# A change to a kernel

A Trainium2 kernel in Tile. Each change is traced through the code before it is run; then its result is given, and at the end why.

## The kernel

This version passes the check below. Lines that stand in the diff are not repeated here, as marked.

~~~python
from contextlib import ExitStack
import concourse.bass as bass
import concourse.tile as tile
from concourse import mybir
from concourse._compat import with_exitstack
F32 = mybir.dt.float32
AF = mybir.ActivationFunctionType
ALU = mybir.AluOpType
PSUM = bass.MemoryType.PSUM
NL = 4
C = 64
K = 3
EPS = 1e-8
SCALE = 1.0 / float((C * K**2) ** 0.5)
BLUR2 = [x / 32.0 for x in (1.0, 6.0, 15.0, 20.0, 15.0, 6.0, 1.0)]
@with_exitstack
def kernel_body(
    ctx: ExitStack,
# ... lines 19 to 37 stand in the diff
    H = L // 2
    HB = B // 2
# ... lines 40 to 192 stand in the diff
                    src = wd[c if r == 0 else 1 - c]
                    nc.tensor.matmul(
                        ps[cols, r, k * C : (k + K) * C],
                        woi[rows, 2, k, :],
                        src[rows, :],
                        start=(k == 0),
                        stop=(k == K - 1),
                        skip_group_check=True,
                    )
        st = []
        for r in range(2):
            t = s_pool.tile([P, 5, C], F32, tag="S", name=f"S{q}_{r}")
            nc.scalar.activation(
                t.rearrange("c a o -> c (a o)"),
                ps[:, r, : 5 * C],
                AF.Copy,
                scale=tB[:, q, r : r + 1],
# ... lines 210 to 218 stand in the diff
            else:
                a, lo, m = slice(1, 4, 2), (e + 3) // 2, 2
            for r, rows in enumerate(HALF):
                for c, cols in enumerate(HALF):
                    src = st[c if r == 0 else 1 - c]
                    nc.tensor.matmul(
                        ps[cols, r, lo * C : (lo + m) * C],
                        E[rows, e + 2, :],
                        src[rows, a, :],
                        start=(n == 0),
                        stop=(n == 8),
                        skip_group_check=True,
                    )
        rt = []
        for r in range(2):
            t = r_pool.tile([P, 7, C], F32, tag="R", name=f"R{q}_{r}")
            nc.scalar.activation(
                t.rearrange("c t o -> c (t o)"), ps[:, r, : 7 * C], AF.Copy, scale=tC[:, q, r : r + 1]
# ... lines 237 to 245 stand in the diff
                wf_pool.tile([P, 3, 2, K * C], F32, tag="H", name=f"H{q}"),
            )
        W, H_ = Wq[q]
        for i, cl in enumerate(classes):
            for k in range(K):
                gs = [g for g in range(K) if 0 <= 3 * g + cl - k <= 6]
                lo, hi = 3 * gs[0] + cl - k, 3 * gs[-1] + cl - k + 1
                for r, rows in enumerate(HALF):
                    for c, cols in enumerate(HALF):
                        nc.tensor.matmul(
                            ps[cols, r, (K * i + gs[0]) * C : (K * i + gs[-1] + 1) * C],
                            woi[rows, 0, k, :],
                            rt[c][rows, lo:hi:3, :],
                            start=(k == 0),
                            stop=(k == K - 1),
                            skip_group_check=True,
                        )
        for i, cl in enumerate(classes):
            for r in range(2):
                nc.scalar.activation(
                    W[:, r, cl].rearrange("c g o -> c (g o)"),
                    ps[:, r, K * i * C : K * (i + 1) * C],
# ... lines 268 to 337 stand in the diff
                for c, cols in enumerate(HALF):
                    nc.tensor.matmul(
                        ps[r][cols, : HB * n].rearrange("c (b j) -> c b j", j=n),
                        wio[rows, 0, k, :],
                        Xs0[c][rows, :, k : k + n],
                        start=(k == 0),
                        stop=(k == K - 1),
                    )
# ... lines 346 to 357 stand in the diff
                    odd = part if c == 0 else 1 - part
                    tap = 2 * i + odd
                    col = 2 - i + (c + part if c else 0)
                    nc.tensor.matmul(
                        ps[r][cols, : HB * n].rearrange("c (b j) -> c b j", j=n),
                        g1[rows, tap, :],
                        Ye[c][rows, :, col : col + n],
                        start=(i == 0),
                        stop=(i == K - 1),
                    )
        for h in range(2):
            bs = slice(h * HB, (h + 1) * HB)
            v = ps[h][:, : HB * n].rearrange("c (b j) -> c b j", j=n)
            dst = Ue[h][:, :, 1 + part : 10 : 2]
            nc.vector.tensor_tensor(dst, v, spread(a1[:, bs], n), op=ALU.mult)
    def ends1_bias():
        for h in range(2):
            bs = slice(h * HB, (h + 1) * HB)
            dst = Ue[h][:, :, 1:10]
            nc.vector.scalar_tensor_tensor(
                dst, spread(b1s[:, bs], 9), 2.0, dst, op0=ALU.mult, op1=ALU.add
            )
            for rows, col in ((T, 1), (Bo, 9)):
                dst = Ue[h][rows, :, col]
                nc.vector.scalar_tensor_tensor(
                    dst, b1s[rows, bs], -0.25, dst, op0=ALU.mult, op1=ALU.add
# ... lines 384 to 390 stand in the diff
                    nc.tensor.matmul(
                        ps[r][cols, : HB * n].rearrange("c (b j) -> c b j", j=n),
                        wio[rows, 2, k, :],
                        Ue[c][rows, :, k + r : k + r + n],
                        start=(k == 0),
                        stop=(k == K - 1),
                    )
        for s in range(2):
            v = ps[s][:, : HB * n].rearrange("c (b j) -> c b j", j=n)
# ... lines 400 to 406 stand in the diff
                    lo = i + 2 * c
                    nc.tensor.matmul(
                        ps[r][cols, : HB * n].rearrange("c (b j) -> c b j", j=n),
                        g3[rows, i, :],
                        Ve[c][rows, :, lo : lo + 2 * n - 1 : 2],
                        start=(i == 0),
                        stop=(i == 5),
                    )
        for h in range(2):
            bs = slice(h * HB, (h + 1) * HB)
            v = ps[h][:, : HB * n].rearrange("c (b j) -> c b j", j=n)
            nc.vector.tensor_tensor(Oe[:, bs], v, spread(dm[:, 3, bs], n), op=ALU.mult)
        nc.vector.scalar_tensor_tensor(
            Oe[T], Oe[T], bb[T, 3:4], Xe[T, :, 1:4], op0=ALU.add, op1=ALU.add
        )
# ... lines 422 to 588 stand in the diff
    from concourse.bass_utils import run_bass_kernel_spmd
    x, cond, wts, bs, mw, mb = (
        np.asarray(a)
# ... lines 592 to 608 stand in the diff
    for name, a in ins.items():
        a = np.ascontiguousarray(a)
        arrays[f"in_{name}"] = a
        args.append(
            nc.dram_tensor(f"in_{name}", a.shape, mybir.dt.from_np(a.dtype), kind="ExternalInput").ap()
        )
    args.append(nc.dram_tensor("out_0", x.shape, F32, kind="ExternalOutput").ap())
    with tile.TileContext(nc) as tc:
        kernel_body(tc, *args)
    r = run_bass_kernel_spmd(nc, [arrays], core_ids=[0])
    return r.results[0]["out_0"]
~~~

## The check

Each version is built for the chip and then run in the instruction-level simulator with its race detector on. The run must end, and the outputs must be finite and agree with the reference within bounds. A version can fail by a data race, a semaphore race, a deadlock, NaN or inf, wrong values, a read of memory that it has not written, or a refusal by the build. The simulator fills memory that was never written with NaN and refuses most reads of bytes that still belong to an earlier tile. Tile gives a tile its slot at its first write; tiles of one tag take their slots in the order in which the code first writes them, while other ready work may be reordered; a deadlock over slots is found when the kernel is built.

## Change 1, to the kernel above

~~~diff
--- before.py
+++ after.py
@@ -19,19 +19,13 @@
     tc: tile.TileContext,
     x: bass.AP,
     x_ends: bass.AP,
-    style_t: bass.AP,
-    w_io: bass.AP,
-    w_oi: bass.AP,
-    w1_rev: bass.AP,
-    bias_t: bass.AP,
-    mw_t: bass.AP,
-    mb_t: bass.AP,
-    ident: bass.AP,
+    params_s: bass.AP,
+    params_io: bass.AP,
+    params_oi: bass.AP,
     out: bass.AP,
 ):
     nc = tc.nc
     B, _, L = x.shape
-    S = style_t.shape[0]
     P = 128
     NP = B // 2
     NQ = B // 4
@@ -40,153 +34,132 @@
     NT = 9
     T, Bo = slice(0, C), slice(C, P)
     HALF = (T, Bo)
+    nc_v, nc_a, nc_g = nc.vector, nc.scalar, nc.gpsimd
+    ctx.enter_context(tc.manual_schedule())
     const = ctx.enter_context(tc.tile_pool(name="const", bufs=1))
     setup = ctx.enter_context(tc.tile_pool(name="setup", bufs=2))
     wd_pool = ctx.enter_context(tc.tile_pool(name="wd_pool", bufs=4))
     s_pool = ctx.enter_context(tc.tile_pool(name="s_pool", bufs=4))
     r_pool = ctx.enter_context(tc.tile_pool(name="r_pool", bufs=4))
     wf_pool = ctx.enter_context(tc.tile_pool(name="wf_pool", bufs=3))
-    tpool = ctx.enter_context(tc.tile_pool(name="tpool", bufs=3))
+    tpool = ctx.enter_context(tc.tile_pool(name="tpool", bufs=4))
     mpool = ctx.enter_context(tc.tile_pool(name="mpool", bufs=2))
     gpool = ctx.enter_context(tc.tile_pool(name="gpool", bufs=2))
     opool = ctx.enter_context(tc.tile_pool(name="opool", bufs=4))
     ps_conv = ctx.enter_context(tc.tile_pool(name="ps_conv", bufs=2, space=PSUM))
     ps_w = ctx.enter_context(tc.tile_pool(name="ps_w", bufs=1, space=PSUM))
     ps_y = ctx.enter_context(tc.tile_pool(name="ps_y", bufs=1, space=PSUM))
-    styT = const.tile([S, B], F32, name="styT")
-    nc.sync.dma_start(styT, style_t)
-    mwT = const.tile([S, NL, 2, C], F32, name="mwT")
-    mb = const.tile([P, NL], F32, name="mb")
-    bb = const.tile([P, NL], F32, name="bb")
-    wio = const.tile([P, NL, K, C], F32, name="wio")
-    woi = const.tile([P, NL, K, C], F32, name="woi")
-    w1r = const.tile([P, K, C], F32, name="w1r")
-    idn = const.tile([P, C], F32, name="idn")
-    for h, rows in enumerate(HALF):
-        nc.scalar.dma_start(mwT[:, :, h, :], mw_t)
-        nc.scalar.dma_start(wio[rows], w_io)
-        nc.sync.dma_start(mb[rows], mb_t)
-        nc.sync.dma_start(bb[rows], bias_t)
-    for h, rows in enumerate(HALF):
-        nc.scalar.dma_start(woi[rows], w_oi)
-        nc.scalar.dma_start(w1r[rows], w1_rev)
-        nc.scalar.dma_start(idn[rows], ident)
+    NM = NL * 2 * C
+    par_s = const.tile([P, NM + B + 2 * NL], F32, name="par_s")
+    par_io = const.tile([P, (NL + 1) * K * C], F32, name="par_io")
+    par_oi = const.tile([P, NL * K * C + C], F32, name="par_oi")
+    nc.sync.dma_start(par_s, params_s)
+    nc.scalar.dma_start(par_io, params_io)
+    nc.sync.dma_start(par_oi, params_oi)
+    mwT = par_s[:, :NM].rearrange("s (l c) -> s l c", l=NL)
+    styT = par_s[:, NM : NM + B]
+    mb = par_s[:, NM + B : NM + B + NL]
+    bb = par_s[:, NM + B + NL :]
+    wio = par_io[:, : NL * K * C].rearrange("i (l k o) -> i l k o", l=NL, k=K)
+    w1r = par_io[:, NL * K * C :].rearrange("i (k o) -> i k o", k=K)
+    woi = par_oi[:, : NL * K * C].rearrange("o (l k i) -> o l k i", l=NL, k=K)
+    idn = par_oi[:, NL * K * C :]
     NX = 6
     Xs = [const.tile([P, L + 4], F32, name=f"X{i}") for i in range(NX)]
     def load(p):
-        src = x[2 * p : 2 * p + 2].rearrange("s c l -> (s c) l")
-        nc.sync.dma_start(Xs[p % NX][:, 1 : L + 1], src)
+        if p < NP:
+            src = x[2 * p : 2 * p + 2].rearrange("s c l -> (s c) l")
+            nc.sync.dma_start(Xs[p % NX][:, 1 : L + 1], src)
+    one = const.tile([P, 1], F32, name="one")
+    E = const.tile([P, NT, C], F32, name="E")
+    nc_v.memset(one, 1.0)
+    nc_v.memset(E, 0.0)
+    nc_a.activation(one, one, AF.Sqrt)
+    for X in Xs:
+        nc_g.memset(X[:, 0:1], 0.0)
+        nc_g.memset(X[:, L + 1 : L + 4], 0.0)
+    for p in range(NX):
+        load(p)
     Xe = const.tile([P, B, 8], F32, name="Xe")
-    nc.gpsimd.memset(Xe[T, :, 0:1], 0.0)
-    nc.gpsimd.memset(Xe[Bo, :, 7:8], 0.0)
-    nc.sync.dma_start(Xe[T, :, 1:8], x_ends[0])
-    nc.sync.dma_start(Xe[Bo, :, 0:7], x_ends[1])
-    for X in Xs:
-        nc.gpsimd.memset(X[:, 0:1], 0.0)
-        nc.gpsimd.memset(X[:, L + 1 : L + 4], 0.0)
-    for p in range(4):
-        load(p)
     def unit(pool, name):
         return pool.tile([P, 2, 512], F32, tag="u", name=name)
-    def wps(name):
-        return unit(ps_conv, name)[:, 0, :]
-    def two(name):
-        u = unit(ps_conv, name)
-        return [u[:, 0, :], u[:, 1, :]]
+    ORDER = (2, 3, 1, 0)
     sc = const.tile([P, NL, B], F32, name="sc")
+    ssq = const.tile([P, NL, B], F32, name="ssq")
+    var = const.tile([P, NL, B], F32, name="var")
     dm = const.tile([P, NL, B], F32, name="dm")
-    for l in range(NL):
-        pt = wps(f"ps_s{l}")
-        nc.tensor.matmul(
-            pt[:, :B], mwT[:, l].rearrange("s h c -> s (h c)"), styT, start=True, stop=True
-        )
-        nc.vector.tensor_scalar(
-            sc[:, l, :], pt[:, :B], mb[:, l : l + 1], SCALE, op0=ALU.add, op1=ALU.mult
-        )
     wsq = const.tile([P, NL, K, C], F32, name="wsq")
-    nc.vector.tensor_mul(wsq, wio, wio)
-    q2 = const.tile([P, NL, 2, C], F32, name="q2")
-    nc.vector.tensor_add(q2[:, :, 0, :], wsq[:, :, 0, :], wsq[:, :, 1, :])
-    nc.vector.tensor_add(q2[:, :, 0, :], q2[:, :, 0, :], wsq[:, :, 2, :])
-    nc.vector.tensor_copy(q2[:, :, 1, :], q2[:, :, 0, :])
-    ssq = const.tile([P, NL, B], F32, name="ssq")
-    nc.vector.tensor_mul(ssq, sc, sc)
-    var = const.tile([P, NL, B], F32, name="var")
-    for l in range(NL):
-        pt = wps(f"ps_d{l}")
-        nc.tensor.matmul(
-            pt[:, :B],
-            q2[:, l].rearrange("i h o -> i (h o)"),
-            ssq[:, l, :],
-            start=True,
-            stop=True,
-        )
-        nc.vector.tensor_scalar(var[:, l, :], pt[:, :B], 0.5, EPS, op0=ALU.mult, op1=ALU.add)
-    nc.scalar.activation(dm, var, AF.Sqrt)
-    nc.vector.reciprocal(dm, dm)
+    mbs = const.tile([P, NL], F32, name="mbs")
+    nc_v.tensor_scalar_mul(mbs, mb, SCALE)
+    ps = unit(ps_conv, "psM")
+    for l in ORDER:
+        nc.tensor.matmul(ps[:, 0, l * B : (l + 1) * B], mwT[:, l], styT, start=True, stop=True)
+    for l in ORDER:
+        v = ps[:, 0, l * B : (l + 1) * B]
+        nc_a.activation(ssq[:, l, :], v, AF.Square, bias=mbs[:, l : l + 1], scale=SCALE)
+        nc_v.tensor_scalar(sc[:, l, :], v, mb[:, l : l + 1], SCALE, op0=ALU.add, op1=ALU.mult)
+    psV = unit(ps_conv, "psV")
+    for l in ORDER:
+        nc_a.activation(wsq[:, l], wio[:, l], AF.Square)
+        for k in range(K):
+            for cols in HALF:
+                nc.tensor.matmul(
+                    psV[cols, 0, l * B : (l + 1) * B],
+                    wsq[T, l, k, :],
+                    ssq[T, l, :],
+                    start=(k == 0),
+                    stop=(k == K - 1),
+                )
+    def table(name, src, two, mul=None, scale=None):
+        t = const.tile([P, NQ, 2], F32, name=name)
+        for rows, sel in zip(HALF, two):
+            sel = sel if isinstance(sel, tuple) else (sel,)
+            n = 2 // len(sel)
+            for i, s in enumerate(sel):
+                v, m = (
+                    z if z is None else z.rearrange("c (q s) -> c q s", s=4)[rows, :, s]
+                    for z in (src, mul)
+                )
+                dst = t[rows, :, n * i : n * (i + 1)]
+                if mul is None:
+                    nc_v.tensor_scalar(dst, v, 1.0 if scale is None else scale, None, op0=ALU.mult)
+                else:
+                    nc_v.tensor_mul(dst, v, m)
+        return t
+    def blur(i, j):
+        for b in range(i, j):
+            dst = E[:, b : b + K, :]
+            nc_v.scalar_tensor_tensor(dst, w1r, BLUR2[b], dst, op0=ALU.mult, op1=ALU.add)
     nw = const.tile([P, NL, B], F32, name="nw")
-    nc.vector.tensor_mul(nw, dm, dm)
-    nc.vector.tensor_mul(nw, nw, var)
-    nc.vector.tensor_scalar(nw, nw, -0.5, 1.5, op0=ALU.mult, op1=ALU.add)
-    nc.vector.tensor_mul(dm, dm, nw)
-    Da = const.tile([P, B], F32, name="Da")
-    Db = const.tile([P, B], F32, name="Db")
-    Dc = const.tile([P, B], F32, name="Dc")
-    nc.vector.tensor_mul(Da, sc[:, 3, :], dm[:, 2, :])
-    nc.vector.tensor_mul(Db, sc[:, 2, :], sc[:, 1, :])
-    nc.vector.tensor_mul(Dc, dm[:, 1, :], dm[:, 0, :])
-    def table(name, src, pairs):
-        t = const.tile([P, NQ, 2], F32, name=name)
-        v = src.rearrange("c (q s) -> c q s", s=4)
-        for j, two in enumerate(pairs):
-            for rows, s in zip(HALF, two):
-                nc.gpsimd.tensor_copy(t[rows, :, j], v[rows, :, s])
-        return t
-    tA = table("tA", Da, ((0, 1), (3, 2)))
-    tD = table("tD", dm[:, 3, :], ((0, 1), (3, 2)))
-    tB = table("tB", Db, ((0, 3), (2, 1)))
-    tC = table("tC", Dc, ((0, 2), (1, 3)))
-    t0 = table("t0", sc[:, 0, :], ((0, 1), (2, 3)))
-    t0h = const.tile([P, NQ, 2], F32, name="t0h")
-    nc.gpsimd.tensor_scalar_mul(t0h, t0, 0.5)
-    ones = const.tile([P, P], F32, name="ones")
-    nc.gpsimd.memset(ones, 0.0)
-    nc.gpsimd.memset(ones[T, :C], 1.0)
-    nc.gpsimd.memset(ones[Bo, C:], 1.0)
-    D3 = {}
-    def spread_d3(i):
-        n = 8
-        dg = setup.tile([P, n, C], F32, tag="dg", name=f"dg{i}")
-        d = tD.rearrange("c q j -> c (q j)")[:, n * i : n * (i + 1)]
-        nc.vector.tensor_tensor(
-            dg,
-            idn[:, None, :].to_broadcast([P, n, C]),
-            d[:, :, None].to_broadcast([P, n, C]),
-            op=ALU.mult,
-        )
-        ps = unit(ps_w, f"psD{i}")[:, 0, :]
-        nc.tensor.matmul(ps, ones, dg.rearrange("c n o -> c (n o)"), start=True, stop=True)
-        D3[i] = setup.tile([P, n, C], F32, tag="D3", name=f"D3_{i}")
-        nc.scalar.copy(D3[i].rearrange("c n o -> c (n o)"), ps)
-    E = const.tile([P, NT, C], F32, name="E")
-    nc.vector.memset(E, 0.0)
-    for b, f in enumerate(BLUR2):
-        dst = E[:, b : b + K, :]
-        nc.vector.scalar_tensor_tensor(dst, w1r, f, dst, op0=ALU.mult, op1=ALU.add)
+    def demod(ls):
+        v, y, n = var[:, ls], dm[:, ls], nw[:, ls]
+        src = psV[:, 0, :].rearrange("c (l b) -> c l b", l=NL)[:, ls]
+        nc_v.tensor_scalar(v, src, EPS, None, op0=ALU.add)
+        nc_a.activation(n, v, AF.Sqrt)
+        nc_v.reciprocal(y, n)
+        nc_v.tensor_mul(n, y, v)
+        nc_v.scalar_tensor_tensor(n, n, -0.5, y, op0=ALU.mult, op1=ALU.mult)
+        nc_v.scalar_tensor_tensor(y, n, 1.5, y, op0=ALU.add, op1=ALU.mult)
+    blur(0, 4)
+    demod(slice(2, 3))
+    ALT, DOWN = slice(0, 4, 2), (slice(3, 4), slice(1, 2))
+    tA = table("tA", sc[:, 3, :], (slice(0, 4, 3), slice(1, 3)), mul=dm[:, 2, :])
+    tB = table("tB", sc[:, 2, :], (ALT, DOWN), mul=sc[:, 1, :])
     w3 = wio[:, 3]
     Wq = {}
     chain = {}
-    def stage1(q):
+    def scale3(q):
         wd = []
         for j in range(2):
-            t = wd_pool.tile([P, K, C], F32, tag="wd", name=f"wd{q}_{j}")
-            n = 2 * (q % 4) + j
-            d3 = D3[q // 4][:, n : n + 1, :].to_broadcast([P, K, C])
-            nc.vector.scalar_tensor_tensor(
-                t, w3, tA[:, q, j : j + 1], d3, op0=ALU.mult, op1=ALU.mult
-            )
-            wd.append(t.rearrange("c k o -> c (k o)"))
-        ps = unit(ps_w, f"psS{q}")
+            t = wd_pool.tile([P, K * C], F32, tag="wd", name=f"wd{q}_{j}")
+            nc_a.activation(
+                t, w3.rearrange("c k o -> c (k o)"), AF.Copy, scale=tA[:, q, j : j + 1]
+            )
+            wd.append(t)
+        chain[q] = wd
+    def stage1(q, pool=None):
+        wd = chain[q]
+        ps = unit(pool or ps_w, f"psS{q}")
         for k in range(K):
             for r, rows in enumerate(HALF):
                 for c, cols in enumerate(HALF):
@@ -210,9 +183,9 @@
             )
             st.append(t)
         chain[q] = st
-    def stage2(q):
+    def stage2(q, pool=None):
         st = chain[q]
-        ps = unit(ps_w, f"psR{q}")
+        ps = unit(pool or ps_w, f"psR{q}")
         for n, e in enumerate((-2, -1, 0, 1, 2, 3, 4, 5, 6)):
             if e % 2 == 0:
                 a, lo, m = slice(0, 5, 2), e // 2 + 1, 3
@@ -237,9 +210,9 @@
             )
             rt.append(t)
         chain[q] = rt
-    def stage3(q, classes):
+    def stage3(q, classes, pool=None):
         rt = chain[q]
-        ps = unit(ps_w, f"psW{q}_{classes[0]}")
+        ps = unit(pool or ps_w, f"psW{q}_{classes[0]}")
         if q not in Wq:
             Wq[q] = (
                 wf_pool.tile([P, 2, K, K, C], F32, tag="Wf", name=f"Wf{q}"),
@@ -268,70 +241,183 @@
                     AF.Copy,
                     scale=(t0h if cl == 0 else t0)[:, q, r : r + 1],
                 )
-        if 1 in classes:
-            b1 = W[:, :, 1, 1, :]
-            nc.vector.tensor_add(b1, b1, idn[:, None, :].to_broadcast([P, 2, C]))
-        if 2 in classes:
-            chain.pop(q)
-            a, b, c = (W[:, :, cl].rearrange("c r g o -> c r (g o)") for cl in range(3))
-            h1, h2, h3 = (H_[:, i] for i in range(3))
-            nc.vector.scalar_tensor_tensor(h2, a, 2.0, c, op0=ALU.mult, op1=ALU.add)
-            nc.vector.tensor_add(h1, h2, b)
-            nc.vector.scalar_tensor_tensor(h3, c, 3.0, h2, op0=ALU.mult, op1=ALU.add)
-            nc.vector.tensor_sub(h2, h2, b)
-            nc.vector.scalar_tensor_tensor(h3, b, 2.0, h3, op0=ALU.mult, op1=ALU.add)
-    def even(name, src):
-        t = const.tile([P, HB], F32, name=name)
-        nc.gpsimd.tensor_copy(t[T], src[T, :HB])
-        nc.gpsimd.tensor_copy(t[Bo], src[Bo, HB:])
-        return t
-    a1 = const.tile([P, B], F32, name="a1")
-    b1s = const.tile([P, B], F32, name="b1s")
-    c0f = const.tile([P, B], F32, name="c0f")
-    c2f = const.tile([P, B], F32, name="c2f")
-    nc.gpsimd.tensor_copy(a1, Db)
-    nc.gpsimd.tensor_scalar_mul(b1s, sc[:, 2, :], bb[:, 1:2])
-    nc.gpsimd.tensor_scalar_mul(c0f, dm[:, 1, :], bb[:, 0:1])
-    nc.gpsimd.tensor_scalar_mul(c2f, sc[:, 3, :], bb[:, 2:3])
-    a0, c0 = even("a0", Dc), even("c0", c0f)
-    a2, c2 = even("a2", Da), even("c2", c2f)
-    def blurred(src, k1, k3, name):
-        lo = setup.tile([P, K, C], F32, tag="lo", name=f"lo_{name}")
-        hi = setup.tile([P, K, C], F32, tag="hi", name=f"hi_{name}")
-        nc.gpsimd.tensor_scalar_mul(lo, src, k1)
-        nc.gpsimd.tensor_scalar_mul(hi, src, k3)
-        g = const.tile([P, 6, C], F32, name=f"g_{name}")
-        nc.gpsimd.tensor_copy(g[:, 0, :], lo[:, 0, :])
-        nc.gpsimd.tensor_add(g[:, 1, :], hi[:, 0, :], lo[:, 1, :])
-        nc.gpsimd.tensor_add(g[:, 2, :], hi[:, 0, :], hi[:, 1, :])
-        nc.gpsimd.tensor_add(g[:, 2, :], g[:, 2, :], lo[:, 2, :])
-        nc.gpsimd.tensor_add(g[:, 3, :], hi[:, 1, :], hi[:, 2, :])
-        nc.gpsimd.tensor_add(g[:, 3, :], g[:, 3, :], lo[:, 0, :])
-        nc.gpsimd.tensor_add(g[:, 4, :], hi[:, 2, :], lo[:, 1, :])
-        nc.gpsimd.tensor_copy(g[:, 5, :], lo[:, 2, :])
-        return g
-    g1 = blurred(woi[:, 1], 0.25, 0.75, "up")
-    g3 = blurred(wio[:, 3], 0.125, 0.375, "down")
+    def residual(q):
+        b1 = Wq[q][0]
+        for r in range(2):
+            v = b1[:, r, 1, 1, :]
+            nc_v.scalar_tensor_tensor(v, idn, t3[:, q, r : r + 1], v, op0=ALU.mult, op1=ALU.add)
+    def combine(q):
+        W, H_ = Wq[q]
+        chain.pop(q)
+        a, b, c = (W[:, :, cl].rearrange("c r g o -> c r (g o)") for cl in range(3))
+        h1, h2, h3 = (H_[:, i] for i in range(3))
+        nc_v.scalar_tensor_tensor(h2, a, 2.0, c, op0=ALU.mult, op1=ALU.add)
+        nc_v.tensor_add(h1, h2, b)
+        nc_v.scalar_tensor_tensor(h3, c, 3.0, h2, op0=ALU.mult, op1=ALU.add)
+        nc_v.tensor_sub(h2, h2, b)
+        nc_v.scalar_tensor_tensor(h3, b, 2.0, h3, op0=ALU.mult, op1=ALU.add)
+    NB = 170
+    NJ = 2 * NB + 2
+    HO = 3 * NB
+    Ts = {}
+    Gs = {}
+    part = {}
+    SLOT = {0: 0, 4: 1, 1: 2, 2: 3, 3: 4}
+    Y = ps_y.tile([P, 2, 512], F32, name="Y")
+    def first_group():
+        for s, rows in enumerate(HALF):
+            for cols in HALF:
+                nc.tensor.matmul(
+                    Y[cols, s, :], idn[rows, :], Xs[0][rows, :512], start=True, stop=True
+                )
+    Yv = Y[:, :, : 3 * NB].rearrange("c s (i j) -> c s i j", i=3)
+    def at(buf, i):
+        return buf[:, i : i + 3 * NJ - 2 : 3]
+    def pre1(p):
+        if p >= NP:
+            return
+        X = Xs[p % NX]
+        Ts[p] = t = tpool.tile([P, 5, NJ], F32, tag="T", name=f"T{p}")
+        Gs[p] = g = gpool.tile([P, 3 * NJ + 1], F32, tag="G", name=f"G{p}")
+        n = 3 * NJ + 1
+        nc_v.scalar_tensor_tensor(
+            g, X[:, :n], -2.0, X[:, 1 : n + 1], op0=ALU.mult, op1=ALU.add
+        )
+        nc_g.tensor_add(t[:, 2], at(g, 2), at(g, 1))
+        nc_g.tensor_sub(t[:, 3], at(g, 2), at(g, 1))
+    def pre2(p):
+        if p >= NP:
+            return
+        X, t, g = Xs[p % NX], Ts[p], Gs.pop(p)
+        def both(i):
+            v = at(g, i)
+            return bass.AP(v.tensor, v.offset, [list(v.ap[0]), [1, 2], [3, NJ]])
+        nc_v.tensor_sub(t[:, 4], at(X, 3), at(X, 1))
+        nc_v.tensor_sub(t[:, 0:2], both(2), both(0))
+        load(p + NX)
+    def product(p, m, ps):
+        W, H_ = Wq[p // 2]
+        r0 = p % 2
+        for g in range(3):
+            for s, rows in enumerate(HALF):
+                for h, cols in enumerate(HALF):
+                    if m in (0, 4):
+                        w = W[rows, r0, m // 2, g, :]
+                    else:
+                        w = H_[rows, m - 1, r0, g * C : (g + 1) * C]
+                    j = NB * h + g
+                    nc.tensor.matmul(
+                        ps[cols, s, :],
+                        w,
+                        Ts[p][rows, SLOT[m], j : j + NB],
+                        start=(g == 0 and m not in (0, 4)),
+                        stop=(g == 2),
+                        skip_group_check=True,
+                    )
+    def m_tile(tag, p, shape=(2, NB)):
+        return mpool.tile([P, *shape], F32, tag=tag, name=f"{tag}_{p}")
+    def convA(p, between=None):
+        if p >= NP:
+            if between:
+                between()
+            return
+        ps = unit(ps_conv, f"psA{p}")
+        m = [ps[:, :, i * NB : (i + 1) * NB] for i in range(3)]
+        product(p, 1, m[0])
+        product(p, 2, m[1])
+        if between:
+            between()
+        product(p, 3, m[2])
+        m1 = m_tile("m1", p)
+        m3 = m_tile("m3", p, (2, 2, NB))
+        nc_a.activation(m1, m[0], AF.Copy, scale=-0.5)
+        nc_a.activation(m3[:, :, 0, :], m[2], AF.Copy, scale=1.0 / 6.0)
+        nc_a.activation(m3[:, :, 1, :], m[2], AF.Copy, scale=4.0 / 6.0)
+        part[p] = (m1, m[1], m3)
+    def seed(p):
+        if p >= NP:
+            return
+        m1, m2, m3 = part.pop(p)
+        u, v = m_tile("u", p), m_tile("v", p)
+        nc_v.scalar_tensor_tensor(u, m2, -1.0 / 6.0, m1, op0=ALU.mult, op1=ALU.add)
+        nc_v.scalar_tensor_tensor(v, m2, 1.0 / 6.0, m1, op0=ALU.mult, op1=ALU.add)
+        nc_v.tensor_add(Yv[:, :, 0::2, :], u[:, :, None, :].to_broadcast([P, 2, 2, NB]), m3)
+        nc_v.scalar_tensor_tensor(
+            Yv[:, :, 1, :], m3[:, :, 0, :], 2.0, v, op0=ALU.mult, op1=ALU.add
+        )
+    def convB(p):
+        product(p, 0, Yv[:, :, 0, :])
+        product(p, 4, Yv[:, :, 2, :])
+        Ts.pop(p)
+        o = opool.tile([P, 2, HO], F32, tag="o", name=f"o{p}")
+        for s in range(2):
+            b = 2 * p + s
+            nc_a.activation(
+                o[:, s, :].rearrange("c (j i) -> c i j", i=3),
+                Yv[:, s],
+                AF.Identity,
+                bias=oc[:, b : b + 1],
+                scale=dm[:, 3, b : b + 1],
+            )
+        for h, rows in enumerate(HALF):
+            dst = out[2 * p : 2 * p + 2, :, 3 + HO * h : 3 + HO * (h + 1)]
+            nc.sync.dma_start(dst.rearrange("s c l -> c s l"), o[rows])
+    def two(name):
+        u = unit(ps_w, name)
+        return [u[:, 0, :], u[:, 1, :]]
+    Xm = const.tile([P, B, 8], F32, name="Xm")
+    Xs0 = [Xm[:, :HB], Xm[:, HB:]]
+    a1, b1s, c0f, c2f, Da = (
+        const.tile([P, B], F32, name=n) for n in ("a1", "b1s", "c0f", "c2f", "Da")
+    )
+    a0, c0, a2, c2 = (const.tile([P, HB], F32, name=n) for n in ("a0", "c0", "a2", "c2"))
+    g1 = const.tile([P, 6, C], F32, name="g1")
+    g3 = const.tile([P, 6, C], F32, name="g3")
     Ye = [const.tile([P, HB, 8], F32, name=f"Ye{s}") for s in range(2)]
     Ue = [const.tile([P, HB, 11], F32, name=f"Ue{s}") for s in range(2)]
     Ve = [const.tile([P, HB, 12], F32, name=f"Ve{s}") for s in range(2)]
     Oe = const.tile([P, B, 3], F32, name="Oe")
-    for t in Ye:
-        nc.gpsimd.memset(t[:, :, 0:1], 0.0)
-        nc.gpsimd.memset(t[:, :, 7:8], 0.0)
-    for t in Ue:
-        nc.gpsimd.memset(t[:, :, 0:1], 0.0)
-        nc.gpsimd.memset(t[:, :, 10:11], 0.0)
-    for t in Ve:
-        nc.gpsimd.memset(t[:, :, 0:2], 0.0)
-        nc.gpsimd.memset(t[:, :, 10:12], 0.0)
+    def vectors():
+        nc_v.tensor_mul(a1, sc[:, 2, :], sc[:, 1, :])
+        nc_v.tensor_mul(Da, sc[:, 3, :], dm[:, 2, :])
+        nc_v.tensor_scalar(c0f, dm[:, 1, :], bb[:, 0:1], None, op0=ALU.mult)
+        nc_v.tensor_scalar(b1s, sc[:, 2, :], bb[:, 1:2], None, op0=ALU.mult)
+        nc_v.tensor_scalar(c2f, sc[:, 3, :], bb[:, 2:3], None, op0=ALU.mult)
+    def zeros():
+        for t in Ye:
+            nc_g.memset(t[:, :, 0:1], 0.0)
+            nc_g.memset(t[:, :, 7:8], 0.0)
+        for t in Ue:
+            nc_g.memset(t[:, :, 0:1], 0.0)
+            nc_g.memset(t[:, :, 10:11], 0.0)
+        for t in Ve:
+            nc_g.memset(t[:, :, 0:2], 0.0)
+            nc_g.memset(t[:, :, 10:12], 0.0)
+        nc_g.memset(g1, 0.0)
+        nc_g.memset(g3, 0.0)
+    def blurred(g, src, k1, k3):
+        for b, f in enumerate((k1, k3, k3, k1)):
+            dst = g[:, b : b + K, :]
+            nc_v.scalar_tensor_tensor(dst, src, f, dst, op0=ALU.mult, op1=ALU.add)
+    def ends_setup0():
+        nc_v.tensor_tensor(Xm, Xe, spread(sc[:, 0, :], 8), op=ALU.mult)
+        for rows, bs in ((T, slice(0, HB)), (Bo, slice(HB, B))):
+            nc_v.tensor_mul(a0[rows], dm[rows, 1, bs], dm[rows, 0, bs])
+            nc_v.tensor_copy(c0[rows], c0f[rows, bs])
+    def ends_setup1():
+        blurred(g1, woi[:, 1], 0.25, 0.75)
+    def ends_setup2():
+        blurred(g3, wio[:, 3], 0.125, 0.375)
+        for rows, bs in ((T, slice(0, HB)), (Bo, slice(HB, B))):
+            nc_v.tensor_copy(a2[rows], Da[rows, bs])
+            nc_v.tensor_copy(c2[rows], c2f[rows, bs])
     def spread(t, n):
         return t[:, :, None].to_broadcast([P, t.shape[1], n])
     def scaled(dst, v, a, c, n):
         nc.vector.tensor_tensor(dst, v, spread(a, n), op=ALU.mult)
-        nc.gpsimd.tensor_tensor(dst, dst, spread(c, n), op=ALU.add)
+        nc.vector.tensor_tensor(dst, dst, spread(c, n), op=ALU.add)
     def ends0():
-        ps = two("psY")
+        ps = two("psEY")
         n = 6
         for k in range(K):
             for r, rows in enumerate(HALF):
@@ -346,12 +432,9 @@
         for s in range(2):
             v = ps[s][:, : HB * n].rearrange("c (b j) -> c b j", j=n)
             scaled(Ye[s][:, :, 1 : 1 + n], v, a0, c0, n)
-    Xm = const.tile([P, B, 8], F32, name="Xm")
-    nc.vector.tensor_tensor(Xm, Xe, spread(sc[:, 0, :], 8), op=ALU.mult)
-    Xs0 = [Xm[:, :HB], Xm[:, HB:]]
     def ends1(part):
         n = 5 - part
-        ps = two(f"psU{part}")
+        ps = two(f"psEU{part}")
         for i in range(K):
             for r, rows in enumerate(HALF):
                 for c, cols in enumerate(HALF):
@@ -384,7 +467,7 @@
                 )
     def ends2():
         n = 8
-        ps = two("psV")
+        ps = two("psEV")
         for k in range(K):
             for r, rows in enumerate(HALF):
                 for c, cols in enumerate(HALF):
@@ -400,7 +483,7 @@
             scaled(Ve[s][:, :, 2 : 2 + n], v, a2, c2, n)
     def ends3():
         n = 3
-        ps = two("psO")
+        ps = two("psEO")
         for i in range(6):
             for r, rows in enumerate(HALF):
                 for c, cols in enumerate(HALF):
@@ -422,167 +505,114 @@
         nc.vector.scalar_tensor_tensor(
             Oe[Bo], Oe[Bo], bb[Bo, 3:4], Xe[Bo, :, 4:7], op0=ALU.add, op1=ALU.add
         )
+    def ends_store(i):
+        bs = slice(i * (B // 4), (i + 1) * (B // 4))
+        for rows, ls in ((T, slice(0, 3)), (Bo, slice(L - 3, L))):
+            nc.sync.dma_start(out[bs, :, ls].rearrange("b c j -> c b j"), Oe[rows, bs])
     oc = const.tile([P, B], F32, name="oc")
-    def constant():
-        w1s = setup.tile([P, C], F32, tag="ws", name="w1s")
-        w2s = setup.tile([P, C], F32, tag="ws2", name="w2s")
-        w3s = setup.tile([P, C], F32, tag="ws3", name="w3s")
-        for t, w in ((w1s, woi[:, 1]), (w2s, wio[:, 2]), (w3s, wio[:, 3])):
-            nc.gpsimd.tensor_add(t, w[:, 0, :], w[:, 1, :])
-            nc.gpsimd.tensor_add(t, t, w[:, 2, :])
-        cur = c0f
-        for l, (w, scale, add, f) in enumerate(
-            ((w1s, a1, b1s, 2.0), (w2s, Da, c2f, 1.0), (w3s, dm[:, 3, :], None, 1.0))
-        ):
-            ps = wps(f"psC{l}")
+    cur = {0: c0f}
+    CONST = (
+        (woi[:, 1], a1, b1s, 2.0),
+        (wio[:, 2], Da, c2f, 1.0),
+        (wio[:, 3], dm[:, 3, :], None, 1.0),
+    )
+    def constant(l):
+        w, scale, add, f = CONST[l]
+        ps = unit(ps_w, f"psC{l}")[:, 0, :B]
+        for k in range(K):
             for cols in HALF:
-                nc.tensor.matmul(ps[cols, :B], w[T, :], cur[T, :], start=True, stop=True)
-            nxt = oc if add is None else setup.tile([P, B], F32, tag=f"cc{l}", name=f"cc{l}")
-            nc.vector.tensor_mul(nxt, ps[:, :B], scale)
-            if add is None:
-                nc.vector.tensor_scalar(nxt, nxt, bb[:, 3:4], None, op0=ALU.add)
-            else:
-                nc.vector.scalar_tensor_tensor(nxt, add, f, nxt, op0=ALU.mult, op1=ALU.add)
-            cur = nxt
-    NB = 170
-    NJ = 2 * NB + 2
-    HO = 3 * NB
-    Ts = {}
-    part = {}
-    SLOT = {0: 0, 4: 1, 1: 2, 2: 3, 3: 4}
-    Y = ps_y.tile([P, 2, 512], F32, name="Y")
-    for s, rows in enumerate(HALF):
-        for cols in HALF:
-            nc.tensor.matmul(
-                Y[cols, s, :], idn[rows, :], Xs[0][rows, :512], start=True, stop=True
-            )
-    Yv = Y[:, :, : 3 * NB].rearrange("c s (i j) -> c s i j", i=3)
-    def pre(p):
-        X = Xs[p % NX]
-        t = tpool.tile([P, 5, NJ], F32, tag="T", name=f"T{p}")
-        g = gpool.tile([P, 3 * NJ + 1], F32, tag="G", name=f"G{p}")
-        n = 3 * NJ + 1
-        nc.vector.scalar_tensor_tensor(
-            g, X[:, :n], -2.0, X[:, 1 : n + 1], op0=ALU.mult, op1=ALU.add
-        )
-        def at(buf, i):
-            return buf[:, i : i + 3 * NJ - 2 : 3]
-        def both(i):
-            v = at(g, i)
-            return bass.AP(v.tensor, v.offset, [list(v.ap[0]), [1, 2], [3, NJ]])
-        nc.vector.tensor_sub(t[:, 0:2], both(2), both(0))
-        nc.vector.tensor_add(t[:, 2], at(g, 2), at(g, 1))
-        nc.vector.tensor_sub(t[:, 3], at(g, 2), at(g, 1))
-        nc.vector.tensor_sub(t[:, 4], at(X, 3), at(X, 1))
-        Ts[p] = t
-    def product(p, m, ps):
-        W, H_ = Wq[p // 2]
-        r0 = p % 2
-        for g in range(3):
-            for s, rows in enumerate(HALF):
-                for h, cols in enumerate(HALF):
-                    if m in (0, 4):
-                        w = W[rows, r0, m // 2, g, :]
-                    else:
-                        w = H_[rows, m - 1, r0, g * C : (g + 1) * C]
-                    j = NB * h + g
-                    nc.tensor.matmul(
-                        ps[cols, s, :],
-                        w,
-                        Ts[p][rows, SLOT[m], j : j + NB],
-                        start=(g == 0 and m not in (0, 4)),
-                        stop=(g == 2),
-                        skip_group_check=True,
-                    )
-    def m_tile(tag, p, shape=(2, NB)):
-        return mpool.tile([P, *shape], F32, tag=tag, name=f"{tag}_{p}")
-    def convA(p):
-        ps = unit(ps_conv, f"psA{p}")
-        m = [ps[:, :, i * NB : (i + 1) * NB] for i in range(3)]
-        for i in range(3):
-            product(p, i + 1, m[i])
-        m1, u, v = (m_tile(n, p) for n in ("m1", "u", "v"))
-        m3 = m_tile("m3", p, (2, 2, NB))
-        for s in range(2):
-            b = 2 * p + s
-            nc.scalar.activation(
-                m1[:, s, :], m[0][:, s, :], AF.Identity, bias=oc[:, b : b + 1], scale=-0.5
-            )
-        nc.scalar.activation(m3[:, :, 0, :], m[2], AF.Copy, scale=1.0 / 6.0)
-        nc.scalar.activation(m3[:, :, 1, :], m[2], AF.Copy, scale=4.0 / 6.0)
-        nc.vector.scalar_tensor_tensor(u, m[1], -1.0 / 6.0, m1, op0=ALU.mult, op1=ALU.add)
-        nc.vector.scalar_tensor_tensor(v, m[1], 1.0 / 6.0, m1, op0=ALU.mult, op1=ALU.add)
-        part[p] = (m3, u, v)
-    def seed(p):
-        m3, u, v = part.pop(p)
-        nc.vector.tensor_add(
-            Yv[:, :, 0::2, :], u[:, :, None, :].to_broadcast([P, 2, 2, NB]), m3
-        )
-        nc.vector.scalar_tensor_tensor(
-            Yv[:, :, 1, :], m3[:, :, 0, :], 2.0, v, op0=ALU.mult, op1=ALU.add
-        )
-    def convB(p):
-        product(p, 0, Yv[:, :, 0, :])
-        product(p, 4, Yv[:, :, 2, :])
-        Ts.pop(p)
-        o = opool.tile([P, 2, HO + 4], F32, tag="o", name=f"o{p}")
-        nc.scalar.copy(o[:, :, 3 : 3 + HO].rearrange("c s (j i) -> c s i j", i=3), Yv)
-        bs = slice(2 * p, 2 * p + 2)
-        nc.gpsimd.tensor_copy(o[T, :, 0:3], Oe[T, bs, :])
-        nc.gpsimd.tensor_copy(o[Bo, :, HO + 1 : HO + 4], Oe[Bo, bs, :])
-        nc.sync.dma_start(
-            out[bs, :, : HO + 3].rearrange("s c l -> c s l"), o[T, :, : HO + 3]
-        )
-        nc.sync.dma_start(
-            out[bs, :, HO + 3 :].rearrange("s c l -> c s l"), o[Bo, :, 3 : HO + 4]
-        )
-    spread_d3(0)
+                nc.tensor.matmul(
+                    ps[cols], w[T, k, :], cur[l][T, :], start=(k == 0), stop=(k == K - 1)
+                )
+        if add is None:
+            nc_v.tensor_mul(oc, ps, scale)
+            nc_v.tensor_scalar(oc, oc, bb[:, 3:4], None, op0=ALU.add)
+        else:
+            nxt = setup.tile([P, B], F32, tag="cc", name=f"cc{l}")
+            nc_v.tensor_mul(nxt, ps, scale)
+            nc_v.scalar_tensor_tensor(nxt, add, f, nxt, op0=ALU.mult, op1=ALU.add)
+            cur[l + 1] = nxt
+    scale3(0)
     stage1(0)
-    constant()
-    ends0()
+    blur(4, 7)
+    demod(slice(0, 2))
+    tC = table("tC", dm[:, 1, :], (slice(0, 2), slice(2, 4)), mul=dm[:, 0, :])
+    scale3(1)
+    stage1(1, ps_conv)
     stage2(0)
-    ends1(0)
-    ends1(1)
-    ends1_bias()
+    TWO = (ALT, slice(1, 4, 2))
+    t0 = table("t0", sc[:, 0, :], TWO)
+    t0h = table("t0h", sc[:, 0, :], TWO, scale=0.5)
+    demod(slice(3, 4))
+    t3 = table("t3", dm[:, 3, :], TWO, mul=var[:, 3, :])
+    first_group()
+    pre1(0)
+    pre2(0)
+    stage2(1, ps_conv)
     stage3(0, (0, 1))
-    pre(0)
-    ends2()
-    stage3(0, (2,))
-    stage1(1)
-    ends3()
-    stage2(1)
-    pre(1)
+    residual(0)
+    stage3(0, (2,), ps_conv)
+    combine(0)
+    scale3(2)
     stage3(1, (0, 1))
+    stage3(1, (2,), ps_conv)
+    pre1(1)
+    pre2(1)
+    vectors()
+    stage1(2)
     convA(0)
+    pre1(2)
     seed(0)
-    stage3(1, (2,))
+    pre2(2)
+    constant(0)
+    residual(1)
+    combine(1)
+    nc.sync.dma_start(Xe, x_ends)
+    zeros()
+    EXTRA = {
+        1: (ends_setup0, None),
+        2: (ends_setup1, ends0),
+        3: (ends_setup2, lambda: ends1(0)),
+        4: (None, lambda: ends1(1)),
+        5: (ends1_bias, None),
+        6: (None, ends2),
+        7: (None, ends3),
+        8: (lambda: ends_store(0), None),
+        9: (lambda: ends_store(1), None),
+        10: (lambda: ends_store(2), None),
+        11: (lambda: ends_store(3), None),
+    }
     for q in range(NQ):
         p = 2 * q
-        more = q + 2 < NQ
-        for i in (4, 5):
-            if p + i < NP:
-                load(p + i)
-        convA(p + 1)
-        if more:
-            if q % 4 == 2:
-                spread_d3((q + 2) // 4)
-            stage1(q + 2)
+        c, s = q + 2, q + 3
+        extra, on_pe = EXTRA.get(q, (None, None))
+        pre1(p + 3)
+        if q == 0:
+            on_pe = lambda: constant(1)
+        convA(p + 1, on_pe)
+        if q == 0:
+            constant(2)
+        if c < NQ:
+            stage2(c)
         convB(p)
-        if q + 1 < NQ:
-            pre(p + 2)
-        if more:
-            stage2(q + 2)
         seed(p + 1)
-        if q + 1 < NQ:
-            convA(p + 2)
-        if more:
-            stage3(q + 2, (0, 1))
+        if s < NQ:
+            scale3(s)
+        if c < NQ:
+            stage3(c, (0, 1))
+        pre2(p + 3)
+        convA(p + 2, (lambda: stage3(c, (2,))) if c < NQ else None)
+        if s < NQ:
+            stage1(s)
+        if c < NQ:
+            residual(c)
+            combine(c)
         convB(p + 1)
-        if q + 1 < NQ:
-            pre(p + 3)
-            seed(p + 2)
-        if more:
-            stage3(q + 2, (2,))
+        pre1(p + 4)
+        seed(p + 2)
+        pre2(p + 4)
+        if extra:
+            extra()
 def kernel(x, cond_512, L0_cond_weights, L0_cond_biases, L0_cond_mod_w, L0_cond_mod_b):
     import numpy as np
     import concourse.bacc as bacc
@@ -592,17 +622,39 @@
         for a in (x, cond_512, L0_cond_weights, L0_cond_biases, L0_cond_mod_w, L0_cond_mod_b)
     )
     L = x.shape[2]
+    zero = np.zeros_like(x[:, :, :1])
+    ends = np.stack(
+        [np.concatenate(e, 2) for e in ((zero, x[:, :, :7]), (x[:, :, L - 7 :], zero))]
+    )
+    twice = lambda a: np.concatenate([a, a], 0)
+    flat = lambda a: a.reshape(C, -1)
+    mod = mw.transpose(2, 0, 1)
     ins = {
         "x": x,
-        "x_ends": np.stack([x[:, :, :7], x[:, :, L - 7 :]]).transpose(0, 2, 1, 3),
-        "style_t": cond.T,
-        "w_io": wts.transpose(2, 0, 3, 1),
-        "w_oi": wts.transpose(1, 0, 3, 2),
-        "w1_rev": wts[1].transpose(1, 2, 0)[:, ::-1],
-        "bias_t": bs.T,
-        "mw_t": mw.transpose(2, 0, 1),
-        "mb_t": mb.T,
-        "ident": np.eye(C, dtype=np.float32),
+        "x_ends": ends.transpose(0, 2, 1, 3).reshape(2 * C, -1, 8),
+        "params_s": np.concatenate(
+            [
+                np.stack([mod, mod], 2).reshape(mod.shape[0], -1),
+                cond.T,
+                twice(mb.T),
+                twice(bs.T),
+            ],
+            1,
+        ),
+        "params_io": twice(
+            np.concatenate(
+                [
+                    flat(wts.transpose(2, 0, 3, 1)),
+                    flat(wts[1].transpose(1, 2, 0)[:, ::-1]),
+                ],
+                1,
+            )
+        ),
+        "params_oi": twice(
+            np.concatenate(
+                [flat(wts.transpose(1, 0, 3, 2)), np.eye(C, dtype=np.float32)], 1
+            )
+        ),
     }
     nc = bacc.Bacc("TRN2", target_bir_lowering=False, num_devices=1)
     arrays, args = {}, []
~~~

### Trace

1. Diff, in order.
- Signature: eight small inputs become `params_s`, `params_io`, `params_oi`; `S` goes.
- Pools: `tc.manual_schedule()` is entered; `tpool` goes to 4 bufs.
- Constants: three DMAs and views; `load` is guarded; six X loads are issued early.
- Setup: `psM` and `psV` in `ps_conv`; new `table`, `blur`, `demod`; `tD`, `D3`, `ones` go.
- Stages: `scale3` is split from `stage1`, and an optional pool is passed to the stages.
- `residual` and `combine` are split from `stage3`; `pre` becomes `pre1`/`pre2`; `convA` takes `between`.
- Ends: setup moves into `EXTRA`; `Oe` is stored by its own DMAs; `constant(l)` runs in three parts.
- Host: the packed arrays.

2. What is B? `psV[:, 0, :].rearrange("c (l b) -> c l b", l=NL)` gives b = 128, while the matmuls write at `l * B`. These agree only for B = 128. The old `ends2` has HB * 8 columns in one 512-column bank, and the four `ends_store` calls with slices of `B // 4` fit too. `EXTRA` reaching 11 needs NQ of at least 12. B = 128 gives HB = 64, NP = 64, NQ = 32. From `HO = 510`, L = 1026. B itself is set by an input shape that is not printed.

3. Host packing. `par_s` is 512 + 128 + 8 = 648 columns over 128 rows, so the style size must be 128; the concatenation needs it and the shape is not printed. `wts.transpose(2,0,3,1)` flattens to (l k o), matching `wio`; `transpose(1,0,3,2)` to (l k i), matching `woi`. The `w1r` and identity blocks sit last, as the views take them. `x_ends` becomes [128, 128, 8] with the zero in column 0 above and column 7 below, which replaces the two memsets exactly.

4. PSUM bits in setup. `psM` takes four complete matmuls with `start=True` in columns 0, 128, 256, 384. The Trainium skill's PSUM page says a first matmul clears bits over bank × quadrants, not data; nothing accumulates afterwards, so it is harmless. In `psV` the order is l, then k, then cols: the three k of one l finish before the next l starts, and T and Bo are different quadrants. Only rows T contract, so the old doubling and 0.5 both go. ACT and DVE both read `psM`; Tile serializes same-bank pairs of two engines within a tile.

5. Demodulation algebra. With v = sum + EPS: n = sqrt(v), y = 1/n, n = y·v, n = -0.5·n·y, y = (n + 1.5)·y. This is the old Newton step. `ssq` is (SCALE·v + SCALE·mb)², equal to sc². `demod(slice(2,3))` precedes `tA`, `demod(slice(0,2))` precedes `tC`, and `demod(slice(3,4))` precedes `t3`.

6. Do the tables keep the sample mapping? `tA`: T takes 0, 3 and Bo 1, 2, as before. `tB`: T 0, 2 and Bo 3, 1 through the two-slice `DOWN` with n = 1. `tC`: T 0, 1, Bo 2, 3. `t0`: T 0, 2, Bo 1, 3. All equal the old pairs.

7. Is dropping `D3` right? Output demodulation was a factor on the o columns of `wd`. Now `convB` applies `scale=dm[:, 3, b : b + 1]` on output partitions, with channel o in both halves because `psV[cols]` is filled for both. The identity becomes idn · t3 with t3 = dm·var ≈ 1/dm, so identity times dm returns 1. `oc` includes dm and bias already, and is added after scaling; its old entry through `m1` is removed. Consistent.

8. PSUM slots. `ps_conv` 2×2, `ps_w` 2, `ps_y` 2 banks: eight. Conv order: psM, psV, psS1, psR1, psW0_2, psW1_2, psA0, psA1. psS1 takes psM's slot, already read. psR1 needs psV's slot or psS1's; `demod(slice(3, 4))`, the last reader of psV, is written before `stage2(1, ps_conv)`. psA0 is held until `seed(0)`; convA(1) has the other slot, and convA(2) follows `seed(1)`. In `ps_w`, every unit is consumed inside its function: psS0, psR0, psW0_0, psW1_0, psS2, psC0, psC1, psC2, psR2, psW2_0, psW2_2, psS3. `between` evacuates its unit before product 3. No cycle.

9. SBUF slots.
- T: 0, 1, 2 before the loop, 3 at the start of q=0, and 4 at its end after `convB(0)`. At q=1 T5 needs T1, released by `convB(1)`. At q=15, T33 needs T29, released by the last convB of q=14.
- Wf: 0, 1, then 2 at q=0; Wf3 at q=1 follows `convB(1)`.
- S, R and wd hold two tiles per q with four slots, each group read before its slot returns. G alternates pre1/pre2. `cc` has two tiles and two slots.

10. Last trips. q=29: c=31 uses the stage1(31) of q=28; s=32 is skipped. q=30: pre1(63), convA(61), convA(62). q=31: convA(63), seed(63), convA(64) returns with `between` None, convB(63). No chain entry is missing.

11. X and g bounds. NJ = 342, g has 1027 columns; `both(2)` reaches 3 + 1023 = 1026, inside. X has 1030 columns. `load(p + NX)` follows pre2(p), the last reader of that buffer; for p = 0 `first_group` also precedes it.

12. Y accumulation. `first_group` sets bits on all 512 columns of both banks with finite data, since `Xs[0]` columns 0:512 are memset and loaded. `seed` writes by DVE, and products 0 and 4 have no start, so they add. No later start touches Y. Bank s is written by one row half only, so no two row tiles meet in a bank.

13. Are the ends written before read? `vectors()` precedes `constant(0)`; constant(1) and (2) precede `convB(0)`, which reads `oc`. Xe and zeros come before the loop. setup0 at q=1 feeds ends0 at q=2; g1 at the end of q=2 feeds ends1(0) at q=3; setup2 at q=3 feeds ends2 (q=6) and ends3 (q=7); stores run at 8 to 11. `blurred` with offsets 0..3 reproduces the six old taps, on memset zeros.

14. Output coverage. Main stores cover 3:513 and 513:1023; end stores cover 0:3 and 1023:1026. They are disjoint and complete.

15. Operand rules. GpSimd touches only SBUF. Each VectorE instruction has at most one PSUM input: `m2` with `m1`, `ps` with `scale`. PSUM writes are fp32.

16. Space. Constants: parameters 9760, X 24720, E 2304, Xe and Xm 8192, five 2048 tables, wsq 3072, ends and vectors about 26,000 bytes; near 84,400 in all. Rotating pools: 1024 + 3072 + 5120 + 7168 + 27648 + 27360 + 13600 + 8216 + 16320 = 109,528. About 194,000 bytes against about 208 KiB usable, more than 5 KiB clear.

17. Manual order. If the context keeps code order, every dependence found points backwards, so in-order queues cannot block each other. What `manual_schedule` does is not printed.

18. Weighing. No fault was found. The riskiest new access is `demod`'s late read of `psV` while `ps_conv` is reused; `demod(slice(3, 4))` ahead of `stage2(1, ps_conv)` closes it. The remaining doubt lies in the unprinted style size and the scheduling context. The forecast is a pass.

Verdict before the run: it passes the check (chance of passing: 87 in 100).

### Result

The version passed the check.

## Why change 1 passed

A near version read memory that it had not written, or went out of bounds:

~~~text
RuntimeError: Attempt to read data for sbuf tensor X3_105 (id: 12) accessed memory that's partially uninitialized
~~~

From that version to this one:

~~~diff
--- before.py
+++ after.py
@@ -79,5 +79,5 @@
         nc_g.memset(X[:, 0:1], 0.0)
         nc_g.memset(X[:, L + 1 : L + 4], 0.0)
-    for p in range(3):
+    for p in range(NX):
         load(p)
     Xe = const.tile([P, B, 8], F32, name="Xe")
~~~

The place most easily broken is the X input. The change makes refills start at pair 6: `pre2(p)` ends with `load(p + NX)`, and `NX = 6`. So the prologue alone must fill `Xs[0]` to `Xs[5]` for pairs 0 to 5. `for p in range(NX):` does that, and every later pair is loaded by the `pre2` that comes six pairs earlier, after that buffer's last read.

The near version has `for p in range(3):`, so of the first six pairs only 0, 1 and 2 are loaded before the loop. No other call loads pair 3, 4 or 5. The first of them to be used is pair 3: `pre1(p + 3)` at q = 0 reads `X[:, :n]` from `Xs[3]`, where only the border memsets have written. The message names `X3_105` as "partially uninitialized", which fits that buffer exactly; `pre1(3)` is the likely reader, since the message does not name the instruction.

In the older kernel `for p in range(4):` was enough, because its loop loaded `p + 4` and `p + 5` itself. The rule comes from the code and the message: each buffer needs a load for its first pair.

On a chip. No chip run of this version is shown, and a pass in the simulator leaves that open.

The trace in hindsight. Step 2's L = 1026 is false. In the kernel before the change, `out[bs, :, HO + 3 :]` is filled from `o[Bo, :, 3 : HO + 4]`, which has 511 columns, so L = 513 + 511 = 1024. Two numbers fall with it: X has 1028 columns, not the 1030 of step 11, though the reads still end inside it, and the six X buffers take 24,672 bytes, not the 24,720 of step 16. Step 14 is false too: the end stores cover 0:3 and 1021:1024, so they overlap the main stores at columns 1021 and 1022, and the trace did not weigh the order of those writes. The other numbers of steps 9 to 11 and the other byte sums of step 16 recount the same. The forecast rested on all closures together; for X, step 11 settled bounds and the refill of a used buffer, but no step counted that the prologue covers pairs 0 to 5 before `load(p + NX)` begins at 6. Step 1 only lists "six X loads are issued early". That is the gap the near version falls into. Step 17 rested on the unprinted meaning of `manual_schedule`, step 3 on an unprinted style size, and step 2 inferred B. The pass shows that the builder accepted the packing and the schedule, and that slots and space held for these inputs.

To carry over. When a change moves a ring buffer's refill to a distance equal to the ring's length, check that the prologue loads one item for every buffer, and find the load for each of the first items by number.
